# A change to a kernel

A Trainium2 kernel in raw Bass. Each change is traced through the code before it is run; then its result is given, and at the end why.

## The inputs

From the reference program:

~~~python
kernel_name = 'mk_adj_preln_d1_adj_512_47839d'
_drawn_inputs = setup_inputs
def setup_inputs(seed: int = 0):
    np.random.seed(seed)
    _w = jnp.asarray
    def _rec_inputs():
        import jax
        import jax.numpy as jnp
        _gk = jax.random.key(seed)
        x = -0.0005963 + 1.001 * jax.random.normal(jax.random.fold_in(_gk, 1), (6144, 512), jnp.float32)
        _a = jax.random.bernoulli(jax.random.fold_in(_gk, 2), 0.000651042, (6144, 6144))
        _a = jnp.logical_or(_a, jnp.swapaxes(_a, -1, -2))
        _a = jnp.logical_or(_a, jnp.eye(6144, dtype=bool))
        adj = _a.astype(jnp.int32)
        return x, adj
    x, adj = _rec_inputs()
    def _L0_gnn_setup():
        import jax, jax.numpy as jnp
        import numpy as np
        N = 6144
        IN_FEATS = 512
        OUT_FEATS = 64
        NHEADS = 8
        ALPHA = 0.2
        NEG_BIG = -9000000000000000.0
        key = jax.random.key(seed)
        k_x, k_adj, k_w, k_a1, k_a2 = jax.random.split(key, 5)
        x = jax.random.normal(k_x, (N, IN_FEATS), dtype=jnp.float32)
        adj = jax.random.randint(k_adj, (N, N), 0, 2, dtype=jnp.int32)
        gain = 1.414
        bw = gain * np.sqrt(6.0 / (IN_FEATS + OUT_FEATS))
        W = jax.random.uniform(k_w, (NHEADS, IN_FEATS, OUT_FEATS), jnp.float32, -bw, bw)
        ba = gain * np.sqrt(6.0 / (OUT_FEATS + 1))
        a1 = jax.random.uniform(k_a1, (NHEADS, OUT_FEATS), jnp.float32, -ba, ba)
        a2 = jax.random.uniform(k_a2, (NHEADS, OUT_FEATS), jnp.float32, -ba, ba)
        return {'x': x, 'adj': adj, 'W': W, 'a1': a1, 'a2': a2}
    _L0_gnn_all = _L0_gnn_setup()
    _L0_gnn_in = {k: v for k, v in _L0_gnn_all.items() if k in ('W', 'a1', 'a2', )}
    del _L0_gnn_all
    return {
        "x": x,
        "adj": adj,
        "L0_gnn_W": _L0_gnn_in["W"],
        "L0_gnn_a1": _L0_gnn_in["a1"],
        "L0_gnn_a2": _L0_gnn_in["a2"],
    }
def setup_inputs(seed=0):
    import zlib
    import numpy as np
    out = dict(_drawn_inputs(seed))
    spreads = {}
    factors = {}
    for name, (base, spread) in spreads.items():
        noise = np.random.default_rng([zlib.crc32(name.encode()), seed]).standard_normal(out[name].shape)
        drawn = base * np.exp(spread * noise) if base else spread * noise
        out[name] = jnp.asarray(drawn.astype(out[name].dtype))
    for name, factor in factors.items():
        out[name] = (out[name] * factor).astype(out[name].dtype)
    return out
~~~

## The kernel

This version passes the check below. Parts that the changes do not touch are left out, as marked.

~~~python
from contextlib import ExitStack
import concourse.bass as bass
from concourse import mybir
ALU = mybir.AluOpType
ACT = mybir.ActivationFunctionType
AX_X = mybir.AxisListType.X
BF16 = mybir.dt.bfloat16
F16 = mybir.dt.float16
F32 = mybir.dt.float32
I32 = mybir.dt.int32
U32 = mybir.dt.uint32
P = 128
SLOTS = 24
CHUNKS = 10
LAYERS = 3
ALPHA = 0.2
EPS = 1e-5
TINY = 1e-20
BIG = 3e38
EXP_LSB = 23
EXP_MASK = 0x7F800000
def gat_preln_kernel(nc, x, adj, W, a1, a2, out):
    N, D = x.shape
    H, _, F = W.shape
    T = N // P
    KT = D // P
    HF = H * F
    WORDS = 512
    SLICES = N // WORDS
    EDGES = CHUNKS * P
    ROW = HF + H
    XW = SLOTS + H + 1
    GROUP = 3
    BANKS = -(-CHUNKS // GROUP)
    EXPW = P + XW
    assert N % (2 * P) == 0 and D % P == 0 and HF == 512 and SLICES * WORDS == N and GROUP * EXPW <= 512
    table = nc.dram_tensor("node_table", [N, ROW], F32, kind="Internal").ap()
    w_view = W.rearrange("h (k p) f -> p k h f", p=P)
    with ExitStack() as ctx:
        def sb(name, shape, dt):
            return ctx.enter_context(nc.sbuf_tensor(name, shape, dt))
        def sem(name):
            return ctx.enter_context(nc.semaphore(name))
        bank = [ctx.enter_context(nc.psum_tensor(f"bank{i}", [P, 512], F32)) for i in range(8)]
        words_ps, turned_ps, h_ps, s_ps = bank[0:2], bank[2:4], bank[4:6], bank[6:8]
        expand_ps, acc_ps = bank[0:4], bank[4:8]
        ident = sb("ident", [P, P], F32)
        ident_b = sb("ident_b", [P, P], BF16)
        weigh = sb("weigh", [P, SLICES, P], BF16)
        before = sb("before", [P, P], BF16)
        ones_f = sb("ones_f", [P, P], F32)
        ones2 = sb("ones2", [2, P], BF16)
        low_bits = sb("low_bits", [2, WORDS], F32)
        high_bit = sb("high_bit", [2, WORDS], F32)
        column = sb("column", [2, WORDS], BF16)
        edge_no = sb("edge_no", [P, EDGES], F16)
        edge_less_slot = sb("edge_less_slot", [P, CHUNKS, SLOTS], F32)
        w_sb = sb("w_sb", [P, KT, H, F], F32)
        a_sb = sb("a_sb", [P, 2, HF], F32)
        wa = sb("wa", [P, KT, 2 * H], F32)
        eps = sb("eps", [P, 1], F32)
        minus1 = sb("minus1", [P, 1], F32)
        adj_sb = sb("adj_sb", [P, 3, N], I32)
        mask = sb("mask", [P, 2, N], BF16)
        gath = [adj_sb[:, b, 0:CHUNKS * ROW].bitcast(F32).rearrange("p (c w) -> p c w", c=CHUNKS) for b in range(3)]
        mask_flat = mask[:].rearrange("p b n -> p (b n)")
        row_of = [mask_flat[:, b * 2 * CHUNKS * EXPW:(b + 1) * 2 * CHUNKS * EXPW].bitcast(F32)
                  .rearrange("p (c w) -> p c w", c=CHUNKS) for b in range(3)]
# ... lines 69 to 83 left out
        dense.x, dense.out, dense.att, dense.neg_att, dense.exp_att = (dense_tensor(1, HF) for _ in range(5))
# ... lines 85 to 93 left out
        hn_t = sb("hn_t", [P, 2, D], F32)
        row_sb = sb("row_sb", [P, 2, ROW], F32)
        s2_top = sb("s2_top", [P, H], F32)
# ... lines 97 to 110 left out
        s1_all = sb("s1_all", [P, T, H], F32)
# ... lines 112 to 120 left out
        ok = sb("ok", [P, 4], F32)
# ... lines 122 to 126 left out
        verdict = sb("verdict", [P, 1], I32)
# ... lines 128 to 138 left out
        rden = sb("rden", [P, H], F32)
        att = sb("att", [P, 2, HF], F32)
# ... lines 141 to 145 left out
        w_landed, a1_landed, a2_landed = sem("w_landed"), sem("a1_landed"), sem("a2_landed")
        adj_landed = [sem(f"adj_landed{b}") for b in range(3)]
        x_landed = [sem(f"x_landed{b}") for b in range(3)]
        row_stored = [sem(f"row_stored{b}") for b in range(2)]
        mask_done, words_packed, words_read = sem("mask_done"), sem("words_packed"), sem("words_read")
        var_done, std_done, shift_done, hn_done = sem("var_done"), sem("std_done"), sem("shift_done"), sem("hn_done")
        hn_turned, hn_t_done, h_done = sem("hn_turned"), sem("hn_t_done"), sem("h_done")
        h_copied, s_copied = sem("h_copied"), sem("s_copied")
        listed = sem("listed")
        step = sem("step")
        prep_step, prep_pe, prep_ready = sem("prep_step"), sem("prep_pe"), sem("prep_ready")
        gath_zeroed, gather_begun = sem("gath_zeroed"), sem("gather_begun")
        off_done, pick_done, expanded, row_of_done, index_done = (
            sem("off_done"), sem("pick_done"), sem("expanded"), sem("row_of_done"), sem("index_done"))
# ... lines 160 to 163 left out
        att_done, exp_done, res_done, out_done = sem("att_done"), sem("exp_done"), sem("res_done"), sem("out_done")
        out_stored = [sem(f"out_stored{b}") for b in range(2)]
        verdict_step, verdict_pe = sem("verdict_step"), sem("verdict_pe")
# ... lines 167 to 173 left out
        UNROLL = 6
        assert T % UNROLL == 0
        MULT_DVE = 8
        DVE_PARTS = ((0, 4), (4, MULT_DVE))
        LOG_WORDS = WORDS.bit_length() - 1
        DEGREE_READY, DIAG_READY = 3, 25
        def rows(ap, t):
            return ap[bass.ts(t, P), :]
        def each_tile(eng, step, last_lag, least_lag=0):
            for t in range(least_lag, UNROLL):
                step(t // UNROLL, t % UNROLL, lambda k: 0 <= t - k < T)
            with eng.Fori(1, T // UNROLL - 1) as i:
                for r in range(UNROLL):
                    step(i, r, lambda k: True)
            for t in range(T - UNROLL, T + last_lag):
                step(t // UNROLL, t % UNROLL, lambda k: 0 <= t - k < T)
        def landed(i, r, lag, buffers, each=16):
            return each * (i * (UNROLL // buffers) + (r - lag) // buffers + 1)
        block = ctx.enter_context(nc.Block())
        def must_go_dense(eng):
            eng.wait_ge(verdict_step, 3)
            for b in range(2):
                eng.wait_ge(out_stored[b], 16 * (T // 2))
            return eng.value_load(verdict[0:1, 0:1], min_val=0, max_val=P) < P
# ... lines 198 to 205 left out
                after_tile(t)
        def nothing(t):
            pass
        @block.sync
        def _(sp):
            for k in range(KT):
                sp.dma_start(w_sb[:, k], w_view[:, k]).then_inc(w_landed, 16)
            sp.dma_start(a_sb[:, 0, :], a1.rearrange("h f -> (h f)").partition_broadcast(P)).then_inc(a1_landed, 16)
            sp.dma_start(a_sb[:, 1, :], a2.rearrange("h f -> (h f)").partition_broadcast(P)).then_inc(a2_landed, 16)
            def load(i, r, has):
                t = UNROLL * i + r
                if has(3):
                    sp.wait_ge(mask_done, t - 2)
                sp.dma_start(adj_sb[:, r % 3, :], rows(adj, t)).then_inc(adj_landed[r % 3], 16)
                if has(-1):
                    if has(2):
                        sp.wait_ge(hn_done, t - 1)
                    sp.dma_start(x_sb[:, (r + 1) % 3, :], rows(x, t + 1)).then_inc(x_landed[(r + 1) % 3], 16)
# ... lines 224 to 238 left out
            def dense_x(t):
                sp.wait_ge(dense_tile, t + 1)
                sp.sem_inc(dense_begun, 1)
                sp.dma_start(dense.x, rows(x, t)).then_inc(dense_x_landed, 16)
            def dense_load(v, t, second, c):
                sp.wait_ge(dense_free, v + 1)
                sp.sem_inc(dense_begun, 1)
                sp.dma_start(dense.adj, adj[bass.ts(t, P), bass.ts(c, P)]).then_inc(dense_landed, 16)
                sp.dma_start(dense.nodes, rows(table, c)).then_inc(dense_landed, 16)
# ... lines 248 to 256 left out
        def _(pool):
            nc.gpsimd.memset(ones_f[:], 1.0).then_inc(pool_const, 1)
            nc.gpsimd.memset(ones2[:], 1.0).then_inc(pool_const, 1)
            nc.gpsimd.memset(eps[:], EPS).then_inc(pool_const, 1)
            nc.gpsimd.memset(minus1[:], -1.0).then_inc(pool_const, 1)
            nc.gpsimd.memset(s2_top[:], -BIG).then_inc(pool_const, 1)
            nc.gpsimd.iota(low_bits[:], [[0, WORDS // 256], [-1, 256]], base=255, channel_multiplier=0,
                           allow_small_or_imprecise_dtypes=True).then_inc(pool_const, 1)
            nc.gpsimd.iota(high_bit[:], [[-256, WORDS // 256], [0, 256]], base=WORDS - 256, channel_multiplier=0,
                           allow_small_or_imprecise_dtypes=True).then_inc(pool_const, 1)
            nc.gpsimd.iota(edge_no[:], [[1, EDGES]], base=0, channel_multiplier=0,
                           allow_small_or_imprecise_dtypes=True).then_inc(pool_const, 1)
            nc.gpsimd.iota(edge_less_slot[:], [[P, CHUNKS], [-1, SLOTS]], base=0, channel_multiplier=1,
                           allow_small_or_imprecise_dtypes=True).then_inc(pool_const, 1)
            pool.wait_ge(pool_const, 9)
            nc.gpsimd.affine_select(out=ident[:], in_=ones_f[:], compare_op=ALU.is_equal, fill=0.0, base=0,
                                    pattern=[[-1, P]], channel_multiplier=1).then_inc(pool_const, 1)
            nc.gpsimd.affine_select(out=before[:], in_=ones_f[:], compare_op=ALU.is_gt, fill=0.0, base=0,
                                    pattern=[[1, P]], channel_multiplier=-1).then_inc(pool_const, 1)
            def store_row(i, r, has):
                t = UNROLL * i + r
                if has(1):
                    pool.wait_ge(h_copied, t)
                    pool.wait_ge(s_copied, t)
                    b = (r + 1) % 2
                    pool.dma_start(rows(table, t - 1), row_sb[:, b, :]).then_inc(row_stored[b], 16)
            each_tile(pool, store_row, 1)
            pool.wait_ge(prep_ready, 1)
            for b in range(3):
                nc.gpsimd.memset(gath[b], 0.0).then_inc(gath_zeroed, 1)
            pool.wait_ge(gath_zeroed, 3)
            for b in range(2):
                pool.wait_ge(row_stored[b], 16 * (T // 2))
            def gather(i, r, has):
                t = UNROLL * i + r
                pool.wait_ge(index_done, t + 1)
                if has(3):
                    pool.wait_ge(aggregated, t - 2)
                pool.sem_inc(gather_begun, 1)
                for c in range(CHUNKS):
                    nc.gpsimd.indirect_dma_start(
                        gath[r % 3][:, c, :], None, table, bass.IndirectOffsetOnAxis(index[:, r % 2, c:c + 1], 0),
                        bounds_check=N - 1, oob_is_err=False).then_inc(gathered[r % 3], 16)
            each_tile(pool, gather, 0)
        @block.scalar
        def _(act):
            def node_step(i, r, has):
                t = UNROLL * i + r
                if has(0):
                    b = r % 2
                    act.wait_ge(shift_done, t + 1)
                    if has(2):
                        act.wait_ge(hn_turned, t - 1)
                    nc.scalar.activation(hn[:, b, :], x_sb[:, r % 3, :], ACT.Relu, scale=rstd[:, b, :],
                                         bias=shift[:, b, :]).then_inc(hn_done, 1)
                if has(-1):
                    b = (r + 1) % 2
                    act.wait_ge(var_done, t + 2)
                    nc.scalar.activation(std[:, b, :], mean_var[:, b, 1:2], ACT.Sqrt, bias=eps[:]).then_inc(std_done, 1)
                if has(0):
                    act.wait_ge(adj_landed[r % 3], landed(i, r, 0, 3))
                    if has(2):
                        act.wait_ge(words_packed, t - 1)
                    nc.scalar.activation(mask[:, r % 2, :], adj_sb[:, r % 3, :], ACT.Relu,
                                         accum_out=adj_sum[:, bass.ds(t, 1)]).then_inc(mask_done, 1)
                if has(1):
                    b = (r + 1) % 2
                    act.wait_ge(h_done, t)
                    if has(3):
                        act.wait_ge(row_stored[b], landed(i, r, 3, 2))
                    nc.scalar.copy(row_sb[:, b, 0:HF], h_ps[b][:]).then_inc(h_copied, 1)
            act.wait_ge(pool_const, 11)
            act.wait_ge(var_done, 1)
            nc.scalar.activation(std[:, 0, :], mean_var[:, 0, 1:2], ACT.Sqrt, bias=eps[:]).then_inc(std_done, 1)
            each_tile(act, node_step, 1)
            def distances(t, r, used):
                if used:
                    act.wait_ge(pick_done, t - 1)
                nc.scalar.activation(off[:, r % 2, :], edge_no[:], ACT.Abs,
                                     bias=neg_middle[:, bass.ds(t, 1)]).then_inc(off_done, 1)
            def copy_expanded(t, r, used):
                act.wait_ge(expanded, t + 1)
                if used:
                    act.wait_ge(aggregated, t - 2)
                for g in range(BANKS):
                    n = min(GROUP, CHUNKS - g * GROUP)
                    last = nc.scalar.copy(row_of[r % 3][:, g * GROUP:g * GROUP + n, :],
                                          expand_ps[g][:, 0:n * EXPW].rearrange("p (c w) -> p c w", w=EXPW))
                last.then_inc(row_of_done, 1)
            act.wait_ge(prep_ready, 1)
            for t in range(3):
                distances(t, t, t >= 2)
            copy_expanded(0, 0, False)
            def weigh(b, c):
                for head in range(H):
                    piece = gath[b][:, c, head * F:(head + 1) * F]
                    last = nc.scalar.mul(piece, piece, gath[b][:, c, HF + head:HF + head + 1])
                last.then_inc(act_weighted, 1)
            def edge_step(i, r, has):
                t = UNROLL * i + r
                if has(1):
                    b = (r - 1) % 3
                    act.wait_ge(score_done, t)
                    act.wait_ge(gathered[b], landed(i, r, 1, 3, 16 * CHUNKS))
                    nc.scalar.activation(gath[b][:, :, HF:ROW], score[:, (r - 1) % 2], ACT.Exp).then_inc(prob_done, 1)
                    act.wait_ge(prob_done, t)
                    weigh(b, MULT_DVE)
# ... lines 364 to 383 left out
            def dense_exp(v, t, second, c):
                if second:
                    act.wait_ge(dense_arg, t * T + c + 1)
                    nc.scalar.activation(dense.b, dense.b, ACT.Exp).then_inc(dense_exp_done, 1)
            def dense_elu_exp(t):
                act.wait_ge(dense_att, t + 1)
                nc.scalar.activation(dense.exp_att, dense.neg_att, ACT.Exp).then_inc(dense_elu, 1)
            with act.If(must_go_dense(act)):
                all_visits(act, nothing, dense_exp, nothing, dense_elu_exp)
        @block.vector
        def _(dve):
            dve.wait_ge(pool_const, 11)
            nc.vector.tensor_copy(ident_b[:], ident[:]).then_inc(dve_const, 1)
            for j in range(SLICES):
                nc.vector.tensor_scalar(weigh[:, j, :], ident[:], float(WORDS << (SLICES - 1 - j)), None,
                                        ALU.mult).then_inc(dve_const, 1)
            nc.vector.tensor_scalar(low_bits[:], low_bits[:], ident[0:2, 0:1], None, ALU.mult).then_inc(dve_const, 1)
            dve.wait_ge(dve_const, SLICES + 2)
            nc.vector.scalar_tensor_tensor(out=column[:], in0=high_bit[:], scalar=ident[0:2, 1:2], in1=low_bits[:],
                                           op0=ALU.mult, op1=ALU.add).then_inc(dve_const, 1)
            dve.wait_ge(w_landed, 16 * KT)
            dve.wait_ge(a1_landed, 16)
            dve.wait_ge(a2_landed, 16)
            done = SLICES + 3
            for k in range(KT):
                for s in range(2):
                    scratch = hn[:, s, :]
                    nc.vector.tensor_tensor(scratch, w_sb[:, k].rearrange("p h f -> p (h f)"), a_sb[:, s, :],
                                            ALU.mult).then_inc(dve_const, 1)
                    dve.wait_ge(dve_const, done + 1)
                    nc.vector.tensor_reduce(wa[:, k, s * H:(s + 1) * H], scratch.rearrange("p (h f) -> p h f", h=H),
                                            AX_X, ALU.add).then_inc(dve_const, 1)
                    dve.wait_ge(dve_const, done + 2)
                    done += 2
            def settle(n):
                dve.wait_ge(step, n)
                dve.sem_clear(step)
            def statistics(r, landings):
                dve.wait_ge(x_landed[r % 3], landings)
                nc.vector.bn_stats(stats[:, r % 2, :], x_sb[:, r % 3, :]).then_inc(step, 1)
                settle(1)
                nc.vector.bn_aggr(mean_var[:, r % 2, :], stats[:, r % 2, :]).then_inc(var_done, 1)
            def scale_shift(t, r, used):
                b = r % 2
                dve.wait_ge(std_done, t + 1)
                if used:
                    dve.wait_ge(hn_done, t - 1)
                nc.vector.reciprocal(rstd[:, b, :], std[:, b, :]).then_inc(step, 1)
                settle(1)
                nc.vector.scalar_tensor_tensor(out=shift[:, b, :], in0=mean_var[:, b, 0:1], scalar=-1.0,
                                               in1=rstd[:, b, :], op0=ALU.mult, op1=ALU.mult).then_inc(shift_done, 1)
            def extract(t, words):
                nc.vector.max(keys[:, 0:8], words[:]).then_inc(step, 1)
                dve.wait_ge(step, 1)
                nc.vector.match_replace(left1[:], keys[:, 0:8], words[:], 0.0).then_inc(step, 1)
                dve.wait_ge(step, 2)
                dve.sem_inc(words_read, 1)
                nc.vector.max(keys[:, 8:16], left1[:]).then_inc(step, 1)
                dve.wait_ge(step, 3)
                nc.vector.match_replace(left2[:], keys[:, 8:16], left1[:], 0.0).then_inc(step, 1)
                dve.wait_ge(step, 4)
                nc.vector.max(keys[:, 16:24], left2[:]).then_inc(step, 1)
                dve.wait_ge(step, 5)
                exp_bits = lambda ap: ap.bitcast(I32)
                nc.vector.tensor_scalar(exp_bits(high[:, 0, :]), exp_bits(keys[:]), EXP_MASK, None,
                                        ALU.bitwise_and).then_inc(step, 1)
                nc.vector.tensor_copy(keys_i[:], keys[:]).then_inc(step, 1)
                dve.wait_ge(step, 7)
                nc.vector.tensor_tensor(rest[:, 1, :], keys[:], high[:, 0, :], ALU.subtract).then_inc(step, 1)
                nc.vector.tensor_scalar(col_i[:], keys_i[:], WORDS - 1, None, ALU.bitwise_and).then_inc(step, 1)
                dve.wait_ge(step, 9)
                nc.vector.tensor_scalar(exp_bits(high[:, 1, :]), exp_bits(rest[:, 1, :]), EXP_MASK, None,
                                        ALU.bitwise_and).then_inc(step, 1)
                nc.vector.tensor_scalar(col_f[:], col_i[:], float(1 - WORDS * (127 + LOG_WORDS)), None,
                                        ALU.add).then_inc(step, 1)
                dve.wait_ge(step, 11)
                nc.vector.tensor_tensor(rest[:, 2, :], rest[:, 1, :], high[:, 1, :],
                                        ALU.subtract).then_inc(step, 1)
                dve.wait_ge(step, 12)
                nc.vector.tensor_scalar(exp_bits(high[:, 2, :]), exp_bits(rest[:, 2, :]), EXP_MASK, None,
                                        ALU.bitwise_and).then_inc(step, 1)
                dve.wait_ge(step, 13)
                nc.vector.tensor_scalar(expo[:], exp_bits(high[:].rearrange("p l s -> p (l s)")), EXP_LSB, None,
                                        ALU.logical_shift_right).then_inc(step, 1)
                dve.wait_ge(step, 14)
                nc.vector.scalar_tensor_tensor(
                    out=cand[:].rearrange("p (l s) -> p l s", l=LAYERS), in0=expo[:].rearrange("p (l s) -> p l s", l=LAYERS),
                    scalar=float(WORDS), in1=col_f[:, None, :].broadcast_to([P, LAYERS, SLOTS]),
                    op0=ALU.mult, op1=ALU.add).then_inc(step, 1)
                dve.wait_ge(step, 15)
                nc.vector.max(list_sb[:, 0:8], cand[:]).then_inc(step, 1)
                dve.wait_ge(step, 16)
                nc.vector.match_replace(cand1[:], list_sb[:, 0:8], cand[:], -BIG).then_inc(step, 1)
                dve.wait_ge(step, 17)
                nc.vector.max(list_sb[:, 8:16], cand1[:]).then_inc(step, 1)
                dve.wait_ge(step, 18)
                nc.vector.match_replace(cand2[:], list_sb[:, 8:16], cand1[:], -BIG).then_inc(step, 1)
                dve.wait_ge(step, 19)
                nc.vector.max(list_sb[:, 16:24], cand2[:]).then_inc(step, 1)
                settle(20)
                nc.vector.tensor_scalar(lists[:, bass.ds(t, 1), 0:SLOTS], list_sb[:, None, :], 0.0, None,
                                        ALU.max).then_inc(listed, 1)
            def node_step(i, r, has):
                t = UNROLL * i + r
                if has(-1):
                    statistics(r + 1, landed(i, r, -1, 3))
                if has(1):
                    b = (r + 1) % 2
                    dve.wait_ge(words_packed, t)
                    dve.wait_ge(h_done, t)
                    if has(3):
                        dve.wait_ge(row_stored[b], landed(i, r, 3, 2))
                    nc.vector.tensor_copy(row_sb[:, b, HF:ROW], s_ps[b][:, H:2 * H])
                    nc.vector.tensor_copy(s1_all[:, bass.ds(t - 1, 1), :], s_ps[b][:, None, 0:H])
                    if has(2):
                        dve.wait_ge(s_copied, t - 1)
                    nc.vector.tensor_tensor(s2_top[:], s_ps[b][:, H:2 * H], s2_top[:], ALU.max).then_inc(s_copied, 1)
                    extract(t - 1, words_ps[b])
                if has(-1):
                    scale_shift(t + 1, r + 1, has(1))
                if has(0):
                    dve.wait_ge(hn_turned, t + 1)
                    if has(2):
                        dve.wait_ge(h_done, t - 1)
                    nc.vector.tensor_copy(hn_t[:, r % 2, :], turned_ps[r % 2][:]).then_inc(hn_t_done, 1)
            statistics(0, 16)
            scale_shift(0, 0, False)
            each_tile(dve, node_step, 1)
            prepped = [0]
            def link(instruction):
                prepped[0] += 1
                instruction.then_inc(prep_step, 1)
                dve.wait_ge(prep_step, prepped[0])
            every = lambda ap: ap.rearrange("p (t s) -> p t s", t=T)
            whole, low_part = every(prep_a), every(prep_b)
            dve.wait_ge(listed, T)
            dve.wait_ge(mask_done, T)
            dve.wait_ge(s_copied, T)
            positive = whole[:, :, 0:SLOTS].bitcast(F32)
            link(nc.vector.tensor_scalar(positive, lists[:, :, 0:SLOTS], 0.0, None, ALU.is_gt))
            link(nc.vector.tensor_reduce(degree[:], positive, AX_X, ALU.add))
            link(nc.vector.tensor_copy(degree_b[:], degree[:]))
            degree_ready = prepped[0]
            dve.wait_ge(prep_pe, 2)
# ... lines 528 to 575 left out
            def edge_step(i, r, has):
                t = UNROLL * i + r
                if has(1):
# ... lines 579 to 585 left out
                    nc.vector.scalar_tensor_tensor(out=zl[:], in0=z[:], scalar=ALPHA, in1=z[:], op0=ALU.mult,
                                                   op1=ALU.max).then_inc(step, 1)
                    nc.vector.scalar_tensor_tensor(out=zml[:], in0=zmax[:], scalar=ALPHA, in1=zmax[:], op0=ALU.mult,
                                                   op1=ALU.max).then_inc(step, 1)
                    settle(4)
                    if has(3):
# ... lines 592 to 595 left out
                if has(1):
                    dve.wait_ge(prob_done, t)
                    for c0, c1 in DVE_PARTS:
                        piece = gath[b][:, c0:c1, 0:HF].rearrange("p c (h f) -> p c h f", h=H)
                        nc.vector.tensor_tensor(piece, piece, gath[b][:, c0:c1, HF:ROW, None].broadcast_to(
                            [P, c1 - c0, H, F]), ALU.mult).then_inc(weighted, 1)
                if has(2):
                    b = r % 2
                    den_ps = acc_ps[2 * b + 1][:, HF // 2:HF // 2 + H]
                    dve.wait_ge(aggregated, t - 1)
                    nc.vector.tensor_scalar(den_ok[:, bass.ds(t - 2, 1), :], den_ps[:, None, :], TINY, None,
                                            ALU.is_ge).then_inc(step, 1)
                    nc.vector.tensor_scalar(den[:], den_ps, TINY, None, ALU.max).then_inc(step, 1)
                    dve.wait_ge(step, 2)
                    nc.vector.reciprocal(rden[:], den[:]).then_inc(step, 1)
                    settle(3)
                    if has(4):
                        dve.wait_ge(exp_done, t - 3)
                    for half in range(2):
                        last = nc.vector.tensor_tensor(
                            att[:, b, half * (HF // 2):(half + 1) * (HF // 2)].rearrange("p (h f) -> p h f", f=F),
                            acc_ps[2 * b + half][:, 0:HF // 2].rearrange("p (h f) -> p h f", f=F),
                            rden[:, half * (H // 2):(half + 1) * (H // 2), None].broadcast_to([P, H // 2, F]), ALU.mult)
                    last.then_inc(att_done, 1)
                if has(3):
                    b = (r + 1) % 2
                    dve.wait_ge(exp_done, t - 2)
                    dve.wait_ge(x2_landed[r % 3], landed(i, r, 3, 3))
                    if has(4):
                        dve.wait_ge(res_done, t - 3)
                    nc.vector.scalar_tensor_tensor(out=res1[:], in0=exp_att[:, b, :], scalar=1.0, in1=x_sb[:, r % 3, :],
                                                   op0=ALU.min, op1=ALU.add).then_inc(step, 1)
                    settle(1)
                    if has(5):
                        dve.wait_ge(out_done, t - 4)
                    nc.vector.scalar_tensor_tensor(out=res[:, b, :], in0=att[:, b, :], scalar=0.0, in1=res1[:],
                                                   op0=ALU.max, op1=ALU.add).then_inc(res_done, 1)
                if has(-1):
                    used = (gathered[(r - 1) % 3], landed(i, r, 1, 3, 16 * CHUNKS)) if has(1) else None
# ... lines 635 to 639 left out
            each_tile(dve, edge_step, 3)
            dve.wait_ge(att_done, T)
            nc.vector.tensor_reduce(ok[:, 2:3], den_ok[:].rearrange("p t h -> p (t h)"), AX_X,
                                    ALU.min).then_inc(verdict_step, 1)
            dve.wait_ge(verdict_step, 1)
            nc.vector.tensor_reduce(ok[:, 3:4], ok[:, 0:3], AX_X, ALU.min).then_inc(verdict_step, 1)
            dve.wait_ge(verdict_pe, 1)
            nc.vector.tensor_copy(verdict[0:1, :], expand_ps[0][0:1, 0:1]).then_inc(verdict_step, 1)
            def over_nodes(ap):
                return ap[:, :, None].broadcast_to([P, H, P])
            def over_heads(ap):
                return ap[:, None, :].broadcast_to([P, H, P])
            def alone(instruction):
                instruction.then_inc(step, 1)
                settle(1)
            def dense_start(t):
                alone(nc.vector.memset(dense.top, -BIG))
                alone(nc.vector.memset(dense.den, 0.0))
                alone(nc.vector.memset(dense.acc, 0.0))
            def dense_visit(v, t, second, c):
                dve.wait_ge(dense_landed, (v + 1) * 32)
                nc.vector.tensor_tensor(dense.diag, over_heads(ident[:]), over_nodes(dense.nodes[:, HF:ROW]),
                                        ALU.mult).then_inc(dense_diag, 1)
                alone(nc.vector.tensor_scalar(dense.mask, dense.adj, 0.0, None, ALU.is_gt))
                dve.wait_ge(dense_spread, v + 1)
# ... lines 665 to 719 left out
        def _(pe):
            def node_step(i, r, has):
                t = UNROLL * i + r
                if has(1):
                    b = (r + 1) % 2
                    pe.wait_ge(hn_t_done, t)
                    if has(3):
                        pe.wait_ge(h_copied, t - 2)
                        pe.wait_ge(s_copied, t - 2)
                    for k in range(KT):
                        nc.tensor.matmul(h_ps[b][:], hn_t[:, b, k * P:(k + 1) * P],
                                         w_sb[:, k].rearrange("p h f -> p (h f)"), start=(k == 0), stop=(k == KT - 1))
                        last = nc.tensor.matmul(s_ps[b][:, 0:2 * H], hn_t[:, b, k * P:(k + 1) * P],
                                                wa[:, k, :], start=(k == 0), stop=(k == KT - 1))
                    last.then_inc(h_done, 1)
                if has(0):
                    b = r % 2
                    pe.wait_ge(hn_done, t + 1)
                    if has(2):
                        pe.wait_ge(hn_t_done, t - 1)
                    for k in range(KT):
                        last = nc.tensor.transpose(turned_ps[b][:, k * P:(k + 1) * P], hn[:, b, k * P:(k + 1) * P], ident[:])
                    last.then_inc(hn_turned, 1)
                    pe.wait_ge(mask_done, t + 1)
                    if has(2):
                        pe.wait_ge(words_read, t - 1)
                    nc.tensor.matmul(words_ps[b][:], ones2[:], column[:], start=True, stop=False)
                    for j in range(SLICES):
                        last = nc.tensor.matmul(words_ps[b][:], weigh[:, j, :], mask[:, b, j * WORDS:(j + 1) * WORDS],
                                                start=False, stop=(j == SLICES - 1))
                    last.then_inc(words_packed, 1)
            pe.wait_ge(pool_const, 11)
            pe.wait_ge(w_landed, 16 * KT)
            pe.wait_ge(dve_const, SLICES + 3 + 4 * KT)
            each_tile(pe, node_step, 1)
            pe.wait_ge(prep_step, DEGREE_READY)
            nc.tensor.matmul(words_ps[0][:, 0:T], before[:], degree_b[:], start=True, stop=True).then_inc(prep_pe, 1)
            pe.wait_ge(s_copied, T)
            nc.tensor.transpose(words_ps[1][0:H, 0:P], s2_top[:], ident[:]).then_inc(prep_pe, 1)
            pe.wait_ge(prep_step, DIAG_READY)
            nc.tensor.matmul(turned_ps[0][:, 0:H], ones_f[0:H, :], s2_diag[:], start=True, stop=True).then_inc(prep_pe, 1)
            def expand(t, r, used):
                pe.wait_ge(pick_done, t + 1)
                if used:
                    pe.wait_ge(row_of_done, t)
                for c in range(CHUNKS):
                    one_hot = pick[r % 2][:, c * P:(c + 1) * P]
                    to = expand_ps[c // GROUP][:, (c % GROUP) * EXPW:(c % GROUP + 1) * EXPW]
                    nc.tensor.matmul(to[:, 0:P], one_hot, ident_b[:], start=True, stop=True)
                    nc.tensor.matmul(to[:, P:EXPW], one_hot, part[0][:, bass.ds(t, 1), :].rearrange("p a w -> p (a w)"),
                                     start=True, stop=False)
                    nc.tensor.matmul(to[:, P + SLOTS + 1:EXPW], one_hot,
                                     part2[:, bass.ds(t, 1), :].rearrange("p a w -> p (a w)"), start=False, stop=False)
                    last = nc.tensor.matmul(to[:, P:EXPW], one_hot,
                                            part[1][:, bass.ds(t, 1), :].rearrange("p a w -> p (a w)"),
                                            start=False, stop=True)
                last.then_inc(expanded, 1)
            def edge_step(i, r, has):
                t = UNROLL * i + r
                if has(-1):
                    expand(t + 1, r + 1, True)
                if has(1):
                    b, to = (r - 1) % 3, 2 * ((r + 1) % 2)
                    if has(3):
                        pe.wait_ge(att_done, t - 2)
                    first_of = {c0: n for n, (c0, _) in enumerate(DVE_PARTS)}
                    for c in range(CHUNKS):
                        if c in first_of:
                            pe.wait_ge(weighted, len(DVE_PARTS) * (t - 1) + first_of[c] + 1)
                        if c >= MULT_DVE:
                            pe.wait_ge(act_weighted, (CHUNKS - MULT_DVE) * (t - 1) + c - MULT_DVE + 1)
                        one_hot = row_of[b][:, c, 0:P]
                        nc.tensor.matmul(acc_ps[to][:, 0:HF // 2], one_hot, gath[b][:, c, 0:HF // 2],
                                         start=(c == 0), stop=(c == CHUNKS - 1))
                        last = nc.tensor.matmul(acc_ps[to + 1][:, 0:HF // 2 + H], one_hot, gath[b][:, c, HF // 2:ROW],
                                                start=(c == 0), stop=(c == CHUNKS - 1))
                    last.then_inc(aggregated, 1)
            pe.wait_ge(prep_ready, 1)
            expand(0, 0, False)
            each_tile(pe, edge_step, 1)
            pe.wait_ge(verdict_step, 2)
            nc.tensor.matmul(expand_ps[0][0:1, 0:1], ok[:, 3:4], ones_f[:, 0:1], start=True, stop=True).then_inc(verdict_pe, 1)
            def dense_products(v, t, second, c):
                pe.wait_ge(dense_diag, v + 1)
                for half in range(2):
                    last = nc.tensor.matmul(bank[half][:], ones_f[:], dense.diag[:, half * (H // 2):(half + 1) * (H // 2), :]
                                            .rearrange("p h m -> p (h m)"), start=True, stop=True)
                last.then_inc(dense_spread, 1)
                if second:
                    pe.wait_ge(dense_prob, t * T + c + 1)
                    for h in range(H):
                        last = nc.tensor.transpose(bank[2 + h // (H // 2)][:, (h % (H // 2)) * P:(h % (H // 2) + 1) * P],
                                                   dense.b[:, h, :], ident[:])
                    last.then_inc(dense_turned, 1)
                    pe.wait_ge(dense_copied, t * T + c + 1)
                    for h in range(H):
                        last = nc.tensor.matmul(bank[4][:, h * F:(h + 1) * F], dense.diag[:, h, :],
                                                dense.nodes[:, h * F:(h + 1) * F], start=True, stop=True)
                    last.then_inc(dense_summed, 1)
            with pe.If(must_go_dense(pe)):
                all_visits(pe, nothing, dense_products, nothing, nothing)
def kernel(**inputs):
# ... lines 822 to 827 left out
    for name in ("x", "adj", "L0_gnn_W", "L0_gnn_a1", "L0_gnn_a2"):
        a = _np.ascontiguousarray(inputs[name])
        arrays[f"in_{name}"] = a
        args.append(nc.dram_tensor(f"in_{name}", a.shape, _mybir.dt.from_np(a.dtype), kind="ExternalInput").ap())
    out = nc.dram_tensor("out", inputs["x"].shape, _mybir.dt.float32, kind="ExternalOutput").ap()
# ... lines 833 to 836 left out
~~~

## The check

Each version is built for the chip and then run in the instruction-level simulator with its race detector on. The run must end, and the outputs must be finite and agree with the reference within bounds. A version can fail by a data race, a semaphore race, a deadlock, NaN or inf, wrong values, a read of memory that it has not written, or a refusal by the build. The simulator fills memory that was never written with NaN and refuses most reads of bytes that still belong to an earlier tile.

## Change 1, to the kernel above

~~~diff
--- before.py
+++ after.py
@@ -33,17 +33,21 @@
     GROUP = 3
     BANKS = -(-CHUNKS // GROUP)
     EXPW = P + XW
-    assert N % (2 * P) == 0 and D % P == 0 and HF == 512 and SLICES * WORDS == N and GROUP * EXPW <= 512
+    HALF = HF // 2
+    assert N % (2 * P) == 0 and D % P == 0 and BANKS <= 4 and HF == 512 and SLICES * WORDS == N and GROUP * EXPW <= 512
     table = nc.dram_tensor("node_table", [N, ROW], F32, kind="Internal").ap()
-    w_view = W.rearrange("h (k p) f -> p k h f", p=P)
+    w_view = W.rearrange("(s h) (k p) f -> p k s h f", p=P, s=2)
     with ExitStack() as ctx:
         def sb(name, shape, dt):
             return ctx.enter_context(nc.sbuf_tensor(name, shape, dt))
         def sem(name):
             return ctx.enter_context(nc.semaphore(name))
-        bank = [ctx.enter_context(nc.psum_tensor(f"bank{i}", [P, 512], F32)) for i in range(8)]
-        words_ps, turned_ps, h_ps, s_ps = bank[0:2], bank[2:4], bank[4:6], bank[6:8]
-        expand_ps, acc_ps = bank[0:4], bank[4:8]
+        psum = ctx.enter_context(nc.psum_tensor("psum", [P, 8, 512], F32))
+        bank = [psum[:, i, :] for i in range(8)]
+        words_ps, turned_ps = bank[0:2], bank[2:4]
+        h_ps = [psum[:, 4:6, :], psum[:, 6:8, :]]
+        expand_ps = psum[:, 0:BANKS, :]
+        sum_ps = [psum[:, 4:6, :], psum[:, 6:8, :]]
         ident = sb("ident", [P, P], F32)
         ident_b = sb("ident_b", [P, P], BF16)
         weigh = sb("weigh", [P, SLICES, P], BF16)
@@ -55,9 +59,8 @@
         column = sb("column", [2, WORDS], BF16)
         edge_no = sb("edge_no", [P, EDGES], F16)
         edge_less_slot = sb("edge_less_slot", [P, CHUNKS, SLOTS], F32)
-        w_sb = sb("w_sb", [P, KT, H, F], F32)
+        w_sb = sb("w_sb", [P, KT, 2, HALF + H], F32)
         a_sb = sb("a_sb", [P, 2, HF], F32)
-        wa = sb("wa", [P, KT, 2 * H], F32)
         eps = sb("eps", [P, 1], F32)
         minus1 = sb("minus1", [P, 1], F32)
         adj_sb = sb("adj_sb", [P, 3, N], I32)
@@ -209,7 +212,9 @@
         @block.sync
         def _(sp):
             for k in range(KT):
-                sp.dma_start(w_sb[:, k], w_view[:, k]).then_inc(w_landed, 16)
+                for half in range(2):
+                    sp.dma_start(w_sb[:, k, half, 0:HALF].rearrange("p (h f) -> p h f", f=F),
+                                 w_view[:, k, half]).then_inc(w_landed, 16)
             sp.dma_start(a_sb[:, 0, :], a1.rearrange("h f -> (h f)").partition_broadcast(P)).then_inc(a1_landed, 16)
             sp.dma_start(a_sb[:, 1, :], a2.rearrange("h f -> (h f)").partition_broadcast(P)).then_inc(a2_landed, 16)
             def load(i, r, has):
@@ -324,7 +329,8 @@
                     act.wait_ge(h_done, t)
                     if has(3):
                         act.wait_ge(row_stored[b], landed(i, r, 3, 2))
-                    nc.scalar.copy(row_sb[:, b, 0:HF], h_ps[b][:]).then_inc(h_copied, 1)
+                    nc.scalar.copy(row_sb[:, b, 0:HF].rearrange("p (s w) -> p s w", s=2),
+                                   h_ps[b][:, :, 0:HALF]).then_inc(h_copied, 1)
             act.wait_ge(pool_const, 11)
             act.wait_ge(var_done, 1)
             nc.scalar.activation(std[:, 0, :], mean_var[:, 0, 1:2], ACT.Sqrt, bias=eps[:]).then_inc(std_done, 1)
@@ -338,10 +344,13 @@
                 act.wait_ge(expanded, t + 1)
                 if used:
                     act.wait_ge(aggregated, t - 2)
-                for g in range(BANKS):
-                    n = min(GROUP, CHUNKS - g * GROUP)
-                    last = nc.scalar.copy(row_of[r % 3][:, g * GROUP:g * GROUP + n, :],
-                                          expand_ps[g][:, 0:n * EXPW].rearrange("p (c w) -> p c w", w=EXPW))
+                full, left = CHUNKS // GROUP, CHUNKS % GROUP
+                wide = lambda ap: ap.rearrange("p g (c w) -> p g c w", w=EXPW)
+                last = nc.scalar.copy(row_of[r % 3][:, 0:full * GROUP, :].rearrange("p (g c) w -> p g c w", g=full),
+                                      wide(expand_ps[:, 0:full, 0:GROUP * EXPW]))
+                if left:
+                    last = nc.scalar.copy(row_of[r % 3][:, full * GROUP:CHUNKS, :],
+                                          wide(expand_ps[:, full:full + 1, 0:left * EXPW])[:, 0])
                 last.then_inc(row_of_done, 1)
             act.wait_ge(prep_ready, 1)
             for t in range(3):
@@ -401,17 +410,18 @@
             dve.wait_ge(dve_const, SLICES + 2)
             nc.vector.scalar_tensor_tensor(out=column[:], in0=high_bit[:], scalar=ident[0:2, 1:2], in1=low_bits[:],
                                            op0=ALU.mult, op1=ALU.add).then_inc(dve_const, 1)
-            dve.wait_ge(w_landed, 16 * KT)
+            dve.wait_ge(w_landed, 16 * 2 * KT)
             dve.wait_ge(a1_landed, 16)
             dve.wait_ge(a2_landed, 16)
             done = SLICES + 3
             for k in range(KT):
                 for s in range(2):
                     scratch = hn[:, s, :]
-                    nc.vector.tensor_tensor(scratch, w_sb[:, k].rearrange("p h f -> p (h f)"), a_sb[:, s, :],
+                    nc.vector.tensor_tensor(scratch.rearrange("p (s w) -> p s w", s=2), w_sb[:, k, :, 0:HALF],
+                                            a_sb[:, s, :].rearrange("p (s w) -> p s w", s=2),
                                             ALU.mult).then_inc(dve_const, 1)
                     dve.wait_ge(dve_const, done + 1)
-                    nc.vector.tensor_reduce(wa[:, k, s * H:(s + 1) * H], scratch.rearrange("p (h f) -> p h f", h=H),
+                    nc.vector.tensor_reduce(w_sb[:, k, s, HALF:HALF + H], scratch.rearrange("p (h f) -> p h f", h=H),
                                             AX_X, ALU.add).then_inc(dve_const, 1)
                     dve.wait_ge(dve_const, done + 2)
                     done += 2
@@ -485,20 +495,22 @@
                                         ALU.max).then_inc(listed, 1)
             def node_step(i, r, has):
                 t = UNROLL * i + r
+                if has(1):
+                    dve.wait_ge(words_packed, t)
                 if has(-1):
                     statistics(r + 1, landed(i, r, -1, 3))
                 if has(1):
                     b = (r + 1) % 2
-                    dve.wait_ge(words_packed, t)
+                    extract(t - 1, words_ps[b])
                     dve.wait_ge(h_done, t)
                     if has(3):
                         dve.wait_ge(row_stored[b], landed(i, r, 3, 2))
-                    nc.vector.tensor_copy(row_sb[:, b, HF:ROW], s_ps[b][:, H:2 * H])
-                    nc.vector.tensor_copy(s1_all[:, bass.ds(t - 1, 1), :], s_ps[b][:, None, 0:H])
+                    nc.vector.tensor_copy(row_sb[:, b, HF:ROW], h_ps[b][:, 1, HALF:HALF + H])
+                    nc.vector.tensor_copy(s1_all[:, bass.ds(t - 1, 1), :], h_ps[b][:, 0:1, HALF:HALF + H])
                     if has(2):
                         dve.wait_ge(s_copied, t - 1)
-                    nc.vector.tensor_tensor(s2_top[:], s_ps[b][:, H:2 * H], s2_top[:], ALU.max).then_inc(s_copied, 1)
-                    extract(t - 1, words_ps[b])
+                    nc.vector.tensor_tensor(s2_top[:], h_ps[b][:, 1, HALF:HALF + H], s2_top[:],
+                                            ALU.max).then_inc(s_copied, 1)
                 if has(-1):
                     scale_shift(t + 1, r + 1, has(1))
                 if has(0):
@@ -601,7 +613,7 @@
                             [P, c1 - c0, H, F]), ALU.mult).then_inc(weighted, 1)
                 if has(2):
                     b = r % 2
-                    den_ps = acc_ps[2 * b + 1][:, HF // 2:HF // 2 + H]
+                    den_ps = sum_ps[b][:, 1, HALF:HALF + H]
                     dve.wait_ge(aggregated, t - 1)
                     nc.vector.tensor_scalar(den_ok[:, bass.ds(t - 2, 1), :], den_ps[:, None, :], TINY, None,
                                             ALU.is_ge).then_inc(step, 1)
@@ -611,12 +623,11 @@
                     settle(3)
                     if has(4):
                         dve.wait_ge(exp_done, t - 3)
-                    for half in range(2):
-                        last = nc.vector.tensor_tensor(
-                            att[:, b, half * (HF // 2):(half + 1) * (HF // 2)].rearrange("p (h f) -> p h f", f=F),
-                            acc_ps[2 * b + half][:, 0:HF // 2].rearrange("p (h f) -> p h f", f=F),
-                            rden[:, half * (H // 2):(half + 1) * (H // 2), None].broadcast_to([P, H // 2, F]), ALU.mult)
-                    last.then_inc(att_done, 1)
+                    heads = lambda ap: ap.rearrange("p s (h f) -> p s h f", f=F)
+                    nc.vector.tensor_tensor(
+                        heads(att[:, b, :].rearrange("p (s w) -> p s w", s=2)), heads(sum_ps[b][:, :, 0:HALF]),
+                        rden[:].rearrange("p (s h) -> p s h", s=2)[:, :, :, None].broadcast_to([P, 2, H // 2, F]),
+                        ALU.mult).then_inc(att_done, 1)
                 if has(3):
                     b = (r + 1) % 2
                     dve.wait_ge(exp_done, t - 2)
@@ -644,7 +655,7 @@
             dve.wait_ge(verdict_step, 1)
             nc.vector.tensor_reduce(ok[:, 3:4], ok[:, 0:3], AX_X, ALU.min).then_inc(verdict_step, 1)
             dve.wait_ge(verdict_pe, 1)
-            nc.vector.tensor_copy(verdict[0:1, :], expand_ps[0][0:1, 0:1]).then_inc(verdict_step, 1)
+            nc.vector.tensor_copy(verdict[0:1, :], expand_ps[0:1, 0, 0:1]).then_inc(verdict_step, 1)
             def over_nodes(ap):
                 return ap[:, :, None].broadcast_to([P, H, P])
             def over_heads(ap):
@@ -727,10 +738,9 @@
                         pe.wait_ge(h_copied, t - 2)
                         pe.wait_ge(s_copied, t - 2)
                     for k in range(KT):
-                        nc.tensor.matmul(h_ps[b][:], hn_t[:, b, k * P:(k + 1) * P],
-                                         w_sb[:, k].rearrange("p h f -> p (h f)"), start=(k == 0), stop=(k == KT - 1))
-                        last = nc.tensor.matmul(s_ps[b][:, 0:2 * H], hn_t[:, b, k * P:(k + 1) * P],
-                                                wa[:, k, :], start=(k == 0), stop=(k == KT - 1))
+                        for half in range(2):
+                            last = nc.tensor.matmul(h_ps[b][:, half, 0:HALF + H], hn_t[:, b, k * P:(k + 1) * P],
+                                                    w_sb[:, k, half, :], start=(k == 0), stop=(k == KT - 1))
                     last.then_inc(h_done, 1)
                 if has(0):
                     b = r % 2
@@ -749,7 +759,7 @@
                                                 start=False, stop=(j == SLICES - 1))
                     last.then_inc(words_packed, 1)
             pe.wait_ge(pool_const, 11)
-            pe.wait_ge(w_landed, 16 * KT)
+            pe.wait_ge(w_landed, 16 * 2 * KT)
             pe.wait_ge(dve_const, SLICES + 3 + 4 * KT)
             each_tile(pe, node_step, 1)
             pe.wait_ge(prep_step, DEGREE_READY)
@@ -764,7 +774,7 @@
                     pe.wait_ge(row_of_done, t)
                 for c in range(CHUNKS):
                     one_hot = pick[r % 2][:, c * P:(c + 1) * P]
-                    to = expand_ps[c // GROUP][:, (c % GROUP) * EXPW:(c % GROUP + 1) * EXPW]
+                    to = expand_ps[:, c // GROUP, (c % GROUP) * EXPW:(c % GROUP + 1) * EXPW]
                     nc.tensor.matmul(to[:, 0:P], one_hot, ident_b[:], start=True, stop=True)
                     nc.tensor.matmul(to[:, P:EXPW], one_hot, part[0][:, bass.ds(t, 1), :].rearrange("p a w -> p (a w)"),
                                      start=True, stop=False)
@@ -779,7 +789,7 @@
                 if has(-1):
                     expand(t + 1, r + 1, True)
                 if has(1):
-                    b, to = (r - 1) % 3, 2 * ((r + 1) % 2)
+                    b, to = (r - 1) % 3, sum_ps[(r + 1) % 2]
                     if has(3):
                         pe.wait_ge(att_done, t - 2)
                     first_of = {c0: n for n, (c0, _) in enumerate(DVE_PARTS)}
@@ -789,16 +799,16 @@
                         if c >= MULT_DVE:
                             pe.wait_ge(act_weighted, (CHUNKS - MULT_DVE) * (t - 1) + c - MULT_DVE + 1)
                         one_hot = row_of[b][:, c, 0:P]
-                        nc.tensor.matmul(acc_ps[to][:, 0:HF // 2], one_hot, gath[b][:, c, 0:HF // 2],
+                        nc.tensor.matmul(to[:, 0, 0:HALF], one_hot, gath[b][:, c, 0:HALF],
                                          start=(c == 0), stop=(c == CHUNKS - 1))
-                        last = nc.tensor.matmul(acc_ps[to + 1][:, 0:HF // 2 + H], one_hot, gath[b][:, c, HF // 2:ROW],
+                        last = nc.tensor.matmul(to[:, 1, 0:HALF + H], one_hot, gath[b][:, c, HALF:ROW],
                                                 start=(c == 0), stop=(c == CHUNKS - 1))
                     last.then_inc(aggregated, 1)
             pe.wait_ge(prep_ready, 1)
             expand(0, 0, False)
             each_tile(pe, edge_step, 1)
             pe.wait_ge(verdict_step, 2)
-            nc.tensor.matmul(expand_ps[0][0:1, 0:1], ok[:, 3:4], ones_f[:, 0:1], start=True, stop=True).then_inc(verdict_pe, 1)
+            nc.tensor.matmul(expand_ps[0:1, 0, 0:1], ok[:, 3:4], ones_f[:, 0:1], start=True, stop=True).then_inc(verdict_pe, 1)
             def dense_products(v, t, second, c):
                 pe.wait_ge(dense_diag, v + 1)
                 for half in range(2):
~~~

### Trace

1. Hunks in order, with T=48, KT=4, H=8, F=64, HALF=256, BANKS=4, EXPW=161.
- `HALF` added; `w_view` becomes [128,4,2,4,64].
- One `psum` tensor [128,8,512]: `words_ps` banks 0,1; `turned_ps` 2,3; `h_ps` and `sum_ps` pairs (4,5),(6,7); `expand_ps` 0..3; `s_ps` gone.
- `w_sb` becomes [128,4,2,264]; `wa` removed.
- W load: 8 DMAs on `w_landed`.
- ACT copy of h reads two banks.
- `copy_expanded`: two copies instead of four.
- DVE set-up: wait 128 on `w_landed`; the reduce writes `w_sb[:,k,s,256:264]`.
- DVE `node_step`: `words_packed` wait moved up, `extract` moved before `h_done`, s1/s2 read from `h_ps[b]`.
- `den_ps` re-indexed; one multiply for `att`.
- Verdict operands re-indexed (DVE and PE).
- PE `node_step`: two matmuls of 264 columns per k.
- PE `w_landed` wait; `expand` and aggregation destinations re-indexed.

2. W load. Does the count match? KT×2 = 8 DMAs × 16 = 128 = `16 * 2 * KT` in both DVE and PE. Only the full total is awaited, so every DMA has landed. The destination `w_sb[:,k,half,0:256]` as [128,4,64] matches `w_view[:,k,half]`; half 0 holds heads 0-3, half 1 heads 4-7.

3. Who writes columns 256:264 of `w_sb`? The eight `tensor_reduce` calls, (k,s) for k in 0..3 and s in 0..1, cover them all. The multiply reads only 0:256 of both halves, giving `scratch` in (h f) order against `a_sb[:,s,:]`; the reduce over [128,8,64] yields 8 heads. So half 0 carries W·a1 and half 1 W·a2. `dve_const` ends at 1+12+1+1+16 = 31 = `SLICES + 3 + 4 * KT`, which PE awaits before its first matmul.

4. PE matmuls. For tile 0 (step t=1, b=0): bank 4 columns 0:264 and bank 5 columns 0:264, alternating over k. Each output is under 512 columns and each bank holds one group with `start=(k == 0)`, so neither start clears the other's bits. Bank 4 gives h heads 0-3 plus s1, bank 5 heads 4-7 plus s2. The readers agree: `h_ps[b][:, 1, 256:264]` is s2, `h_ps[b][:, 0:1, 256:264]` is s1. `h_done` rides on the last matmul, and matmuls complete in program order. Overwrite at t=3 waits `h_copied>=1` and `s_copied>=1`, both tile 0's readers; at t=48, both ≥46.

5. New sharing of banks. Before, ACT read banks 4/5 (`h_ps`) and DVE read banks 6/7 (`s_ps`). Now for tile t-1:
- ACT: `act.wait_ge(h_done, t)`, then `nc.scalar.copy(..., h_ps[b][:, :, 0:HALF]).then_inc(h_copied, 1)`, all 128 partitions, both banks.
- DVE: `dve.wait_ge(h_done, t)`, then three reads of `h_ps[b][..., HALF:HALF + H]` in the same two banks, all four quadrants.
Is either ordered after the other? DVE's waits ahead of these reads in step t: `words_packed>=t`, `x_landed`, `step`, `h_done>=t`, `row_stored[b]`, `s_copied>=t-1`. None is `h_copied`.

6. Indirect chains at t=1 (tile 0, banks 4,5). `words_packed>=1` comes from PE step 0, behind `mask_done>=1` of ACT step 0, which precedes ACT's step-1 copy. `has(3)` is false, so no `row_stored` wait exists. ACT's waits in step 1: `shift_done>=2` (DVE step 0), `var_done>=3` (DVE `statistics` at the top of step 1, before the reads), `adj_landed`, `h_done>=1`. None follows `s_copied`. ACT's step-1 copy is therefore unordered with DVE's step-1 reads.
Middle trip t=9, b=0: `row_stored[0] >= landed(1,3,3,2)` = 16×(3+0+1) = 64, four stores (tiles 0,2,4,6); this orders against tile 6, not tile 8. Last trip t=48, b=1: `row_stored[1]` ≥ 16×(24−1+1−1)... computed directly, i=8, r=0: 16×(24+(−3//2)+1) = 16×23 = 368, tiles 1..45; ACT and DVE then both wait only for `h_done>=48`. The gap exists for every tile.

7. Does read against read at disjoint columns matter? The Trainium skill, "PSUM — Partial Sum Buffer", states that ScalarE and VectorE touching one bank and quadrant at once raise a collision error, reads against reads included and even at disjoint columns, with wrong data for the readers; its rule is to guard by bank × quadrant, not address. Moving `extract` in front only delays DVE; it adds no edge. Timing can even bring the two together: at t=1 DVE's extraction of tile 0 starts at `words_packed>=1` plus statistics, while ACT runs the 6144-column mask activation of tile 1 before its copy. This is an unordered pair of engines on one bank.

8. Reordered DVE block otherwise. `statistics` ends in `settle(1)`, clearing `step`, then `extract` counts 1..20 and clears; `scale_shift` follows from zero. Deadlock? `words_packed>=t` at the top needs PE step t-1, which needs `hn_done>=t` (ACT step t-1, behind `shift_done>=t` from DVE step t-2) and `words_read>=t-2` (DVE step t-2). ACT step t-1 also needs `var_done>=t+1`, from DVE step t-1. All are earlier DVE steps, so no cycle forms. `mean_var[(r+1)%2]` rewrite stays behind the same `std_done` wait of the previous `scale_shift`. `extract` reads bank b of `words_ps` while PE writes the other; `words_read>=t-1` still guards reuse.

9. `copy_expanded`. full=3, left=1: source [128,3,3,161] with bank step 512, destination chunks 0..8; then bank 3, columns 0:161, into chunk 9. PE wrote chunk c at bank c//3, offset (c%3)×161, so all read columns are written. The Trainium skill, "SBUF — State Buffer", records that a PSUM step of 2 KiB lands in the next bank of the same partition, which is the intent here. `row_of_done` rises once per tile on the last copy.

10. Edge phase. Tile t-1 aggregates into `sum_ps[(r+1)%2]`; DVE at step t reads tile t-2 from `sum_ps[r%2]`, the same parity, after `aggregated>=t-1`. The merged multiply has one PSUM input, shape [128,2,4,64], `rden` split (s h) correctly, and follows `settle(3)`. `att_done` increments once per tile; PE's `att_done>=t-2` guards overwrite. ACT reads only banks 0..3 in the printed lines. Verdict operands address bank 0, partition 0, column 0 on both sides.

11. The rest of `edge_step`, `dense_visit` and the prep block are left out; their uses of `bank[...]` are not judged. SBUF use is unchanged: 4×2×264 = 4×512 + 4×16 = 2112 words.

12. Weighing. Counts, layouts, accumulation groups and wait cycles close. The one open fault is steps 5-7: ScalarE and VectorE read the same `h_ps` banks with no semaphore between them, from tile 0 onward on every schedule. The doubt is whether the detector flags two readers at disjoint columns of one bank; if it does not, the values trace as correct. The forecast is a PSUM bank conflict reported as a data race at banks 4 and 5.

Verdict before the run: it fails with a data race (chance of passing: 27 in 100).

### Result

The version failed with a data race.

~~~text
PsumBankConflict: PSUM bank conflict (core 0): DVE READ(psum) and the earlier Activation READ(psum) both use PSUM bank 5, partitions 0-31, and nothing orders them: the earlier instruction is Activation instruction #8 and engine DVE is only synchronized with Activation instructions through #4.
Prior Instruction I-1238 : ACT TensorCopy wait:S[h_done]>=1 out=[dt.float32@row_sb_set:[[1040, 128], [1, 512]]] in=[dt.float32@psum_set+2048:[[4096, 128], [512, 2], [1, 256]]]  update:S[h_copied]++1
Current Instruction I-2312 : DVE TensorCopy wait:S[h_done]>=1 out=[dt.float32@row_sb_set+512:[[1040, 128], [1, 8]]] in=[dt.float32@psum_set+2816:[[4096, 128], [1, 8]]] 
~~~

## Trying a fix

Steps 5 to 7 found it. I-1238 is the ACT copy of `h_ps[b]`, I-2312 the DVE copy from `HALF:HALF + H`; both wait only for `h_done`, and both use bank 5. One repair is to order each tile's pair: DVE can wait for `h_copied` at the tile's count, covering all three reads.

~~~diff
--- before.py
+++ after.py
@@ -506,4 +506,5 @@
                     if has(3):
                         dve.wait_ge(row_stored[b], landed(i, r, 3, 2))
+                    dve.wait_ge(h_copied, t)
                     nc.vector.tensor_copy(row_sb[:, b, HF:ROW], h_ps[b][:, 1, HALF:HALF + H])
                     nc.vector.tensor_copy(s1_all[:, bass.ds(t - 1, 1), :], h_ps[b][:, 0:1, HALF:HALF + H])
~~~

At step t ACT's copy raises `h_copied` to t, and all three DVE reads follow it. The copy needs `shift_done` from DVE step t-1 and `var_done` from the statistics ahead of the new wait, so no cycle forms. PE already waits for both readers before it overwrites the banks. Memory use is unchanged. The remaining risk is a second fault in the merged edge-phase reads or in left-out lines that this conflict hid. Chance of passing: 88 in 100.

The patched version passed the check.

The run confirms that the added `h_copied` wait closes the bank 5 conflict, and the check found no second fault behind it; the patched version was not run on a chip. The patch cures the fault, ordering all three DVE reads after ACT's copy of the same tile. It gives up any overlap of that copy with those reads and with DVE's later work of the step. The change otherwise stands whole.

## Why change 1 failed

The rule comes from the Trainium skill, "PSUM — Partial Sum Buffer": two engines must not touch one bank and quadrant at once, even two readers at disjoint columns.

Before the change, s1 and s2 lay in `s_ps` (banks 6, 7), which DVE read, apart from ACT's `h_ps` banks 4, 5.

On a chip the result would be at risk whenever the reads overlap in time: the skill page reports status 1004 and mostly wrong data for colliding readers (not run for this kernel).

The trace in hindsight. Step 5 found the shared banks, step 6 showed that no chain orders the two readers, and step 7 supplied the rule.

One clause of step 6 is false for DVE: "ACT and DVE then both wait only for `h_done>=48`". Besides `row_stored[1]>=368`, which the step itself names for t=48, DVE waits `words_packed>=48` and, before the max, `s_copied>=47`. None of these follows ACT's copy of tile 47, so the finding stands. Step 8's "ends in `settle(1)`" is also inexact: `bn_aggr` follows the settle, but it raises `var_done` and not `step`, so `extract` still counts from zero.

The timing remark in step 7 was a guess, not run. The result settles step 12's doubt: the detector flags two readers at disjoint columns, first in bank 5. The trace named no second fault, and the patched version showed none.

To carry over. When a change moves results into a PSUM bank that holds others, list every engine that reads or writes that bank and find a semaphore chain between any two accesses by different engines that share a quadrant of it. A shared wait on the producer and disjoint columns do not order two readers.
